# A change to a kernel

A Trainium2 kernel in Tile. Each change is traced through the code before it is run; then its result is given, and at the end why.

## The inputs

From the reference program:

~~~python
kernel_name = 'mk_gnn_ffn_d4_gnn_r32_202eb6'
~~~

The reference program's inputs, by name, type and shape:

~~~text
x: float32 [3125, 256]
src: int32 [50000]
dst: int32 [50000]
L0_gnn_W: float32 [256, 256]
L0_gnn_att_src: float32 [4, 64]
L0_gnn_att_dst: float32 [4, 64]
L0_gnn_bias: float32 [256]
L0_ffn_router_w: float32 [8, 256]
L0_ffn_w1: float32 [8, 256, 256]
L0_ffn_b1: float32 [8, 256]
L0_ffn_w2: float32 [8, 256, 256]
L0_ffn_b2: float32 [8, 256]
L1_gnn_W1: float32 [256, 256]
L1_gnn_a1_src: float32 [4, 64]
L1_gnn_a1_dst: float32 [4, 64]
L1_gnn_W2: float32 [256, 256]
L1_gnn_a2_src: float32 [1, 256]
L1_gnn_a2_dst: float32 [1, 256]
L1_ffn_U_i: float32 [256, 256]
L1_ffn_V_i: float32 [256, 256]
L1_ffn_b_i: float32 [256]
L1_ffn_U_f: float32 [256, 256]
L1_ffn_V_f: float32 [256, 256]
L1_ffn_b_f: float32 [256]
L1_ffn_U_c: float32 [256, 256]
L1_ffn_V_c: float32 [256, 256]
L1_ffn_b_c: float32 [256]
L1_ffn_U_o: float32 [256, 256]
L1_ffn_V_o: float32 [256, 256]
L1_ffn_b_o: float32 [256]
L2_gnn_W1: float32 [256, 256]
L2_gnn_b1: float32 [256]
L2_gnn_W2: float32 [256, 256]
L2_gnn_b2: float32 [256]
L2_gnn_W3: float32 [256, 256]
L2_gnn_b3: float32 [256]
L2_ffn_Wr: float32 [256, 8]
L2_ffn_br: float32 [8]
L2_ffn_ln_g: float32 [8, 256]
L2_ffn_ln_b: float32 [8, 256]
L2_ffn_W1: float32 [8, 256, 1024]
L2_ffn_b1: float32 [8, 1024]
L2_ffn_W2: float32 [8, 1024, 256]
L2_ffn_b2: float32 [8, 256]
L3_gnn_W: float32 [256, 256]
L3_ffn_Wg: float32 [256, 8]
L3_ffn_bg: float32 [8]
L3_ffn_W1: float32 [8, 256, 512]
L3_ffn_b1: float32 [8, 512]
L3_ffn_W2: float32 [8, 512, 256]
L3_ffn_b2: float32 [8, 256]
~~~

## The kernel

This version passes the check below. Parts that the changes do not touch are left out, as marked.

~~~python
from contextlib import ExitStack
import concourse.bass as bass
import concourse.tile as tile
from concourse import mybir
from concourse.ap import dram_disjoint_views
from concourse._compat import with_exitstack
from concourse.masks import make_identity
F32 = mybir.dt.float32
I32 = mybir.dt.int32
BF16 = mybir.dt.bfloat16
FP16 = mybir.dt.float16
AF = mybir.ActivationFunctionType
ALU = mybir.AluOpType
AX = mybir.AxisListType
PSUM = bass.MemoryType.PSUM
DRAM = bass.MemoryType.DRAM
P = 128
N = 3125
NT = 25
NP = NT * P
LAST = N - (NT - 1) * P
D = 256
KD = D // P
NH, HC = 4, 64
E = 8
EP, ET = 125, 400
DUMP = NP * NP
GRP = 5
WIN, HALF = 16, 100
CAP, RUN, PICK = 384, 32, 25
# ... lines 31 to 37 stand in the diff
EACH = NP + P
FOUR = 4
SLOTS = (2 * N + E * (P - 1)) // P
# ... lines 41 to 46 stand in the diff
NEG = -1.0e30
# ... lines 48 to 56 stand in the diff
        self.tc, self.nc, self.w, self.out = tc, tc.nc, w, out
        nc = tc.nc
        const = ctx.enter_context(tc.tile_pool(name="const", bufs=1))
        dram = ctx.enter_context(tc.tile_pool(name="dram", bufs=1, space=DRAM))
        self.x = const.tile([P, NT, D], F32, name="x")
        self.ident = const.tile([P, P], F32, name="ident")
        make_identity(nc, self.ident)
        self.ones = const.tile([P, P], F32, name="ones")
# ... lines 65 to 71 stand in the diff
        nc.vector.memset(self.real, 1.0)
        nc.vector.tensor_reduce(self.real[:, NT - 1 :], self.ident[:, 0:LAST], AX.X, ALU.add)
        self.slots = dram.tile([E * EACH, D + 1], F32, name="slots")
        self.results = dram.tile([2 * NP + SLOTS * P, D], F32, name="results")
        self.after = const.tile([P, P], F32, name="after")
        nc.gpsimd.affine_select(
            out=self.after, in_=self.ones, compare_op=ALU.is_gt, fill=0.0, base=0,
            pattern=[[1, P]], channel_multiplier=-1,
        )
        self.from_ = const.tile([P, GROUPED, MANY], I32, name="from")
        self.within = const.tile([P, GROUPED, MANY], F32, name="within")
        self.places = const.tile([P, GROUP], F32, name="places")
        nc.gpsimd.iota(
            self.places, pattern=[[1, GROUP]], base=0, channel_multiplier=0,
            allow_small_or_imprecise_dtypes=True,
# ... lines 87 to 95 stand in the diff
        return ctx.enter_context(self.tc.tile_pool(name=name, bufs=bufs, **kw))
    def load(self, pool, name, shape, rearrange=None, **kw):
        t = pool.tile(shape, F32, name=name)
        src = self.w[name]
        self.nc.sync.dma_start(t, src.rearrange(rearrange, **kw) if rearrange else src)
        return t
    def load_matrix(self, pool, name, cols):
        return self.load(pool, name, [P, KD, cols], "(k p) o -> p k o", p=P)
    def load_row(self, pool, name, cols):
        t = pool.tile([P, cols], F32, name=name)
        self.nc.sync.dma_start(t, self.w[name].to_broadcast([P, cols]))
# ... lines 107 to 111 left out
        for t0 in range(0, NT - 1, 6):
# ... lines 113 to 125 left out
    def norm_stats(self, pool, src):
        nc, few = self.nc, 5
        made = []
# ... lines 129 to 152 left out
        nc, shape = self.nc, list(to.shape)
# ... lines 154 to 183 left out
        dram = self.pool(ctx, "tabdram", 1, space=DRAM)
# ... lines 185 to 193 left out
        def number(name, pattern, rows=P, to=None, channel=0):
# ... lines 195 to 238 left out
        for m, cut in ((HALF, slice(0, 2)), (GROUPED, slice(2, 3))):
# ... lines 240 to 246 left out
        rows = c.tile([HALF, 3, MANY], I32, name="rows")
# ... lines 248 to 289 left out
        self.found = keep.tile([GROUPED, 1], F32, name="found")
# ... lines 291 to 293 left out
        for of, to in ((source, self.from_), (rel, self.within)):
# ... lines 295 to 306 left out
        part = c.tile(sides, I32, name="part")
        low = c.tile(sides, F32, name="low")
        nc.vector.tensor_scalar(part, raw[:, :, :, 0], P - 1, None, op0=ALU.bitwise_and)
        nc.vector.tensor_copy(low, part)
        high = c.tile(sides, F32, name="high")
# ... lines 312 to 325 left out
        nc.vector.scalar_tensor_tensor(key, high, float(WIN), rel, op0=ALU.mult, op1=ALU.add)
# ... lines 327 to 330 left out
        for name, of in (("relt", rel), ("lowt", low), ("keyt", key)):
# ... lines 332 to 345 left out
    def count_degrees(self, ctx, c):
# ... lines 347 to 349 left out
        odd = relt.rearrange("p (q two) j -> p q two j", two=2)[:, :, 1, :]
        out = c.tile([P, HALF, TILES], FP16, name="outside")
        nc.vector.tensor_scalar(out, odd, 0.0, float(WIN), op0=ALU.is_ge, op1=ALU.mult)
        nc.vector.tensor_add(odd, odd, out)
        pd = one.tile([P, 512], F32, name="pd")
        quarter = HALF // 10
        four = [P, quarter, 2 * WIN, 2 * TILES]
        pairs = relt.rearrange("p (q two) j -> p q (two j)", two=2)
        def some(q0):
# ... lines 359 to 363 left out
            for q in range(q0, q0 + quarter):
                t, r = divmod(q, 4)
                for j in range(2 * TILES):
                    nc.tensor.matmul(
                        pd[r * 32 : (r + 1) * 32, t : t + 1], hot[:, q - q0, :, j], self.ones16,
                        start=(j == 0), stop=(j == 2 * TILES - 1), tile_position=(0, r * 32),
# ... lines 370 to 394 stand in the diff
        for t0, n in spans(4):
            pr = psum.tile([P, 512], F32, name="tp")
            for j in range(n):
                nc.tensor.transpose(
                    pr[:, j * P : (j + 1) * P],
                    col[:, t0 + j : t0 + j + 1].to_broadcast([P, P]), self.ident,
                )
            nc.scalar.copy(to[:, t0 * P : (t0 + n) * P], pr[:, : n * P])
    def table(self, keep):
        nc = self.nc
        with ExitStack() as ctx:
# ... lines 406 to 409 left out
            out = self.pool(ctx, "tabout", 2)
            keys = NT * WIN
            few, two = 8, 2
# ... lines 413 to 419 stand in the diff
                        lo = lows.tile(four, BF16, name="lo")
                        of = self.lowt[:, w : w + few, :]
                        nc.vector.tensor_tensor(
                            lo, of.rearrange("p (q two) j -> p q (two j)", two=two).unsqueeze(2)
# ... lines 424 to 467 left out
            before = c.tile([P, P], F32, name="before")
# ... lines 469 to 519 left out
    def degrees(self, ctx, c, wk, di):
# ... lines 521 to 528 left out
        parts = []
        for name, op, value in (
            ("tile", ALU.logical_shift_right, 7), ("row", ALU.bitwise_and, P - 1)
        ):
            nc.vector.tensor_scalar(half, di, value, None, op0=op)
            part = c.tile([EP, ET], F32, name=name)
            nc.vector.tensor_copy(part, half)
            parts.append(part)
        pd = psum.tile([P, 512], F32, name="pd")
        eight = 8
        for t0 in range(0, ET, eight):
            hot = []
            for part, size in zip(parts, (NT, P)):
                three = [EP, eight, size]
                to = wk.tile(three, BF16, name=f"hot{size}")
                nc.vector.tensor_tensor(
                    to, iota[:EP, :size].unsqueeze(1).to_broadcast(three),
                    part[:, t0 : t0 + eight].unsqueeze(2).to_broadcast(three), op=ALU.is_equal,
                )
                hot.append(to)
            for i in range(eight):
                nc.tensor.matmul(
                    pd[:, :NT], hot[1][:, i, :], hot[0][:, i, :],
                    start=(t0 + i == 0), stop=(t0 + i == ET - 1),
                )
        nc.vector.tensor_scalar(self.deg, pd[:, :NT], 1.0, None, op0=ALU.add)
    def table_columns(self, pool, t0, n, width, loops, few=GRP):
        nc = self.nc
# ... lines 557 to 563 stand in the diff
            for t in range(t0, t0 + n):
                if loops and s <= t < s + m:
                    own = c[:, t - s, (t - t0) * P : (t - t0 + 1) * P]
                    nc.vector.tensor_add(own, own, self.ident)
            groups.append(c)
# ... lines 569 to 576 stand in the diff
        nc.sync.dma_start(wt[:, :, :D], self.w[name].rearrange("(k p) o -> p k o", p=P))
        for i, a in enumerate(att):
# ... lines 579 to 584 left out
            nc.vector.tensor_reduce(
                wt[:, :, D + i * nh : D + (i + 1) * nh], prod, AX.X, ALU.add
            )
        return wt
    def values(self, psum, xt, wt, hv, t):
        ph = psum.tile([P, 512], F32, name="tp")
        cols = wt.shape[-1]
        self.product(ph[:, :cols], xt, wt)
        self.nc.scalar.copy(hv[:, t, :], ph[:, :cols])
    def prepare(self, pool, psum, name, nh, hv):
# ... lines 595 to 597 left out
        most = pool.tile([P, nh], F32, name=name + "most")
# ... lines 599 to 605 left out
        pm = psum.tile([P, 512], F32, name="tp")
# ... lines 607 to 620 left out
        for t0, n in spans(5):
# ... lines 622 to 629 left out
        wide, two = 4, min(nh, 2)
        cpool = self.pool(ctx, name + "c", 5)
# ... lines 632 to 646 left out
        for i, (t0, n) in enumerate(chunks):
# ... lines 648 to 670 left out
        for piece in rest:
# ... lines 672 to 675 left out
        low = pool.tile([P, NT, nh], F32, name=name + "low")
        nc.vector.tensor_scalar(low, den, TINY, None, op0=ALU.is_gt)
        nc.vector.tensor_scalar(low, low, -1.0, 1.0, op0=ALU.mult, op1=ALU.add)
        nc.vector.tensor_mul(low, low, need.unsqueeze(2).to_broadcast([P, NT, nh]))
        count = pool.tile([P, 1], F32, name=name + "count")
# ... lines 681 to 684 left out
    def attend4(self, ctx, name, psum, hv, prepared, loops, need, flag, done, ready=None):
# ... lines 686 to 689 left out
        accp = self.pool(ctx, name + "acc", 2, space=PSUM)
# ... lines 691 to 761 left out
        accp = self.pool(ctx, name + "acc", 6, space=PSUM)
# ... lines 763 to 766 left out
            return [accp.tile([P, 512], F32, name="acc") for j in range(n)]
# ... lines 768 to 784 left out
    def gnn0(self, experts):
        nc, x = self.nc, self.x
        with ExitStack() as ctx:
# ... lines 788 to 792 left out
            with ExitStack() as inner:
# ... lines 794 to 800 left out
                work = self.pool(early, "tabwork", 1)
# ... lines 802 to 806 left out
                nc.sync.dma_start(self.results[2 * NP : 2 * NP + P, :], z[:, :D])
                nc.sync.dma_start(self.slots[0:P, :], z)
                stats = self.norm_stats(pc, x)
                xts = {}
                def turn(t):
                    xn = pw.tile([P, D], F32, name="xn")
                    self.normed(xn, x, stats, t)
                    xts[t] = pw.tile([P, KD, P], F32, name="xt")
                    xts["normed"] = nc.vector.scalar_tensor_tensor(
                        x[:, t, :], x[:, t, :], -1.0, xn, op0=ALU.add, op1=ALU.add
                    ).ins
                    return self.transposed(psum, xts[t], xn)
                self.in_line(turn, lambda t: self.values(psum, xts[t], wt, hv, t))
                self.edges_by_column(work, keep, xts["normed"], *edges)
                prepared = self.prepare(prep, psum, "g0a", NH, hv)
# ... lines 822 to 828 stand in the diff
                    nc.scalar.mul(rows[:, h, :], num[:, h, :], inv[:, h : h + 1])
                r = rows.rearrange("p h c -> p (h c)")
                nc.vector.tensor_add(r, r, bias)
                grown = wk.tile([P, D], F32, name="grown")
                nc.scalar.activation(grown, r, AF.Exp)
                nc.scalar.activation(r, r, AF.Relu)
                nc.vector.tensor_add(x[:, t, :], x[:, t, :], r)
                nc.vector.scalar_tensor_tensor(
                    x[:, t, :], grown, 1.0, x[:, t, :], op0=ALU.min, op1=ALU.add
                )
            with ExitStack() as inner:
                psum = self.pool(inner, "g0aps", 2, space=PSUM)
                self.attend4(
                    inner, "g0a", psum, hv, prepared, True, self.real, 1, done, experts.front
                )
                experts.plan(self.pool(inner, "g0plan", 1))
# ... lines 845 to 870 left out
                        xts[t] = pw.tile([P, KD, P], F32, name="xt")
# ... lines 872 to 875 left out
                    rows = wk.tile([P, NH, HC], F32, name="rows")
# ... lines 877 to 887 left out
            def done(t, num, inv):
                nc.vector.scalar_tensor_tensor(
                    x[:, t, :], num, inv, x[:, t, :], op0=ALU.mult, op1=ALU.add
                )
# ... lines 892 to 896 left out
        ph = psum.tile([P, 512], F32, name="tp")
# ... lines 898 to 901 left out
        for a, to in ((att[0], a_src), (att[1], a_dst)):
# ... lines 903 to 912 left out
        wide = 3
        cw = wide * P
        cpool = self.pool(ctx, name + "c", 6)
        one = self.pool(ctx, name + "one", 1)
        two = self.pool(ctx, name + "two", 2)
        accp = self.pool(ctx, name + "acc", 1, space=PSUM)
        psum = self.pool(ctx, name + "ps", 3, space=PSUM)
        for t0, n in spans(wide):
# ... lines 921 to 997 left out
                rows = two.tile([P, NH, HC], F32, name="rows")
# ... lines 999 to 1024 left out
                    xt = pw.tile([P, KD, P], F32, name="xt")
# ... lines 1026 to 1028 left out
            def done(t, rows):
                r = rows.rearrange("p h c -> p (h c)")
                nc.vector.tensor_add(r, r, bias)
                neg = wk.tile([P, D], F32, name="neg")
                nc.vector.tensor_scalar(neg, r, 0.0, None, op0=ALU.min)
                nc.scalar.activation(neg, neg, AF.Exp)
                nc.vector.tensor_scalar(r, r, 0.0, -1.0, op0=ALU.max, op1=ALU.add)
                nc.vector.tensor_add(r, r, neg)
                nc.vector.tensor_add(x[:, t, :], x[:, t, :], r)
            self.attend(ctx, "gen_g0a", NH, True, hv, scores, done)
    def gnn1_general(self):
        nc, x = self.nc, self.x
        with ExitStack() as ctx:
# ... lines 1042 to 1046 left out
            with ExitStack() as first:
                c1 = self.pool(first, "gen_g1const1", 1)
                hv1, scores1 = self.layer_tiles(c1, "gen_g1a", NH)
                with ExitStack() as inner:
# ... lines 1051 to 1056 left out
                    for t in range(NT):
                        xn = pw.tile([P, D], F32, name="xn")
                        self.normed(xn, x, stats, t)
                        xt = pw.tile([P, KD, P], F32, name="xt")
                        self.transposed(psum, xt, xn)
                        self.project(pw, psum, xt, t, wt, att, NH, hv1, scores1)
                psum2 = self.pool(first, "gen_g1ps2", 1, space=PSUM)
                def between(t, rows):
                    r = rows.rearrange("p h c -> p (h c)")
                    nc.vector.tensor_scalar(r, r, 0.0, None, op0=ALU.max)
                    xt = wk.tile([P, KD, P], F32, name="ht")
                    self.transposed(psum2, xt, r)
                    self.project(wk, psum2, xt, t, wt2, att2, 1, hv2, scores2)
                self.attend(first, "gen_g1a", NH, False, hv1, scores1, between)
            def done(t, rows):
                nc.vector.tensor_add(
                    x[:, t, :], x[:, t, :], rows.rearrange("p h c -> p (h c)")
                )
            self.attend(ctx, "gen_g1b", 1, False, hv2, scores2, done)
    def convolve(self, cpool, accp, loops, hs, done, apart=None):
# ... lines 1077 to 1105 stand in the diff
        step, waiting = 0, []
        def later(t0, n):
            for lag, piece in ready(t0, n):
                waiting.append((step + lag, piece))
            waiting.sort(key=lambda entry: entry[0])
        if apart:
            apart.later = later
        for t0 in range(0, dense, wide):
# ... lines 1114 to 1140 stand in the diff
        with ExitStack() as ctx:
            c = self.pool(ctx, name + "const", 1)
            last = self.pool(ctx, name + "hs", 1)
            cpool = self.pool(ctx, name + "c", 3)
# ... lines 1145 to 1156 stand in the diff
            disc = c.tile([P, NT], F32, name="disc")
            if loops:
# ... lines 1159 to 1178 stand in the diff
                xts[t] = wk.tile([P, KD, P], F32, name="xt")
                if bias is not None:
                    nc.vector.tensor_add(x[:, t, :], x[:, t, :], bias)
                return self.transposed(psum, xts[t], xn)
# ... lines 1183 to 1201 stand in the diff
                    for f in range(KD):
# ... lines 1203 to 1211 stand in the diff
                    pt = psum.tile([P, 512], F32, name="tp")
                    xt = wk.tile([P, KD, P], F32, name="xt")
                    for k in range(KD):
                        cut = slice(k * P, (k + 1) * P)
                        nc.tensor.transpose(pt[:, cut], agg[:, cut], self.ident)
# ... lines 1217 to 1255 stand in the diff
        J = D // Q
        W = NG * J
        G, L = GROUPS, CHUNK
        T = G * R * L
        with ExitStack() as ctx:
            c = self.pool(ctx, name + "const", 1)
            us = self.load(c, "lstm_u", [P, KD, Q, W], "(k p) q g j -> p k q (g j)", p=P)
            vs = self.load(c, "lstm_v", [P, KD, Q, W], "p k q g j -> p k q (g j)")
# ... lines 1264 to 1268 left out
            for t, first, rest in ((us, 0.5, 1.0), (vs, 0.25, 0.5)):
                for cut, factor in ((slice(0, 2 * J), first), (slice(2 * J, W), rest)):
# ... lines 1271 to 1280 left out
            def quarters(pz, stationary, moving, start, stop):
                for q in range(Q):
                    s = stationary[q] if isinstance(stationary, list) else stationary
                    m = moving if len(moving.shape) == 2 else moving[:, q, :]
                    made = nc.tensor.matmul(
# ... lines 1286 to 1289 left out
            with ExitStack() as inner:
                wk = self.pool(inner, name + "projwork", 3)
                xt = self.pool(inner, name + "projx", 1).tile([P, KD, NP], F32, name="xt")
# ... lines 1293 to 1384 left out
                last = wk.tile([P, 1], F32, name="last")
# ... lines 1386 to 1393 left out
                count = wk.tile([P, 1], F32, name="count")
# ... lines 1395 to 1408 left out
                    po = psum.tile([P, 512], F32, name="po")
# ... lines 1410 to 1417 left out
class Gathered:
    def __init__(self, net, places, rows, hs, loops, start, each, delay, whole, done):
        self.net, self.rows, self.hs, self.loops, self.done = net, rows, hs, loops, done
# ... lines 1421 to 1442 left out
    def upto(self, share):
        while self.next < NT and (
            self.delay + (self.next + 1 - self.start) * self.each <= share * self.whole
        ):
            self.tile(self.next)
            self.next += 1
    def tile(self, t):
        net, nc = self.net, self.net.nc
        four = [P, QUAD * MANY, GROUP]
        hot = self.hots.tile(four, F32, name="hot")
        w = (t - APART) * QUAD
        within = net.within[:, w : w + QUAD, :].rearrange("p g j -> p (g j)")
        nc.vector.tensor_tensor(
            hot, within.unsqueeze(2).to_broadcast(four),
            net.places.unsqueeze(1).to_broadcast(four), op=ALU.is_equal,
# ... lines 1458 to 1467 stand in the diff
                n = base + j * QUAD + g
                nc.tensor.matmul(
                    acc[g * GROUP : (g + 1) * GROUP, :D], hot[:, g * MANY + j, :], self.got[n],
                    start=(j == 0 and not self.loops), stop=(j == MANY - 1),
                    tile_position=(0, g * GROUP), skip_group_check=True,
                )
                self.fetch(n + 1 + BEHIND)
        self.done(t, acc[:, :D])
class Experts:
    def __init__(self, net, ctx, name, hid, router, w1, b1, w2, b2, bias=None, gain=None,
                 shift=None, keep_tokens=False, weighted=True, store=False,
                 few=2):
        self.net, self.nc, self.tc, self.name, self.hid = net, net.nc, net.tc, name, hid
# ... lines 1481 to 1483 left out
        self.ctx, self.few, self.mats = ctx, few, [None, None]
# ... lines 1485 to 1496 left out
        self.upto = c.tile([P, E], F32, name="upto")
# ... lines 1498 to 1520 left out
        for i, (each, base) in enumerate(((FOUR, 0), (P // FOUR, 0), (P // FOUR, P))):
# ... lines 1522 to 1533 left out
            if i == 0:
                self.spare = c.tile([P, 1], F32, name="spare")
                nc.vector.tensor_mul(number, mine, self.first)
                nc.vector.tensor_reduce(self.spare, number, AX.X, ALU.add)
# ... lines 1538 to 1545 left out
    def begin(self, ctx):
        self.wk = self.net.pool(ctx, self.name + "front", 2)
        self.big = self.net.pool(ctx, self.name + "frontrows", 4 // self.few)
        self.nc.vector.tensor_copy(self.upto, self.first)
        self.sent = 0
    def open_weights(self, which):
        nc, size = self.nc, 2 * self.hid
# ... lines 1553 to 1563 stand in the diff
        nc, n = self.nc, len(src)
        mv = self.wk.tile([P, self.few, 2], F32, name="mv")
        for j, x in enumerate(src):
# ... lines 1567 to 1569 left out
        rstd = self.wk.tile([P, self.few], F32, name="rstd")
        if self.few == 2:
# ... lines 1572 to 1575 left out
        for j, x in enumerate(src):
# ... lines 1577 to 1579 left out
    def front(self, psum, t0, n):
        nc, net, wk, x = self.nc, self.net, self.wk, self.net.x
        few = self.few
        ts = slice(t0, t0 + n)
        src = [x[:, t, :] for t in range(t0, t0 + n)]
        got = {}
        def norm():
            rows = got["rows"] = self.big.tile([P, few, 2, D + 1], F32, name="rows")
# ... lines 1588 to 1647 left out
            nc.vector.tensor_copy(got["rows"][:, :n, :, D], self.rows_to[:, ts, :])
# ... lines 1649 to 1654 left out
            end = wk.tile([P, 3], F32, name="end")
            nc.vector.tensor_reduce(end, ends, AX.X, ALU.add)
            block = wk.tile([P, 3], I32, name="block")
# ... lines 1658 to 1675 left out
                zeros = self.big.tile([P, few, 2, D + 1], F32, name="rows")
# ... lines 1677 to 1702 left out
        count = pool.tile([P, E], F32, name="count")
# ... lines 1704 to 1707 left out
        tiles = pool.tile([P, E], F32, name="tiles")
        nc.vector.tensor_copy(tiles, whole)
        last = pool.tile([P, E], F32, name="last")
# ... lines 1711 to 1719 left out
        experts = pool.tile([P, E], F32, name="experts")
# ... lines 1721 to 1739 left out
        left = pool.tile([P, SLOTS], F32, name="left")
# ... lines 1741 to 1745 left out
        nc.vector.tensor_scalar(self.valid, left, self.place, None, op0=ALU.is_gt)
# ... lines 1747 to 1759 left out
        nc.vector.tensor_scalar(start, start, float(P), None, op0=ALU.mult)
# ... lines 1761 to 1766 left out
    def weights(self, pool):
# ... lines 1768 to 1782 left out
        for r in range(2):
# ... lines 1784 to 1788 left out
            nc.vector.tensor_reduce(share[:, :, r], mine, AX.X, ALU.add)
# ... lines 1790 to 1792 left out
    def run(self, planned=False):
        nc, net, tc, x = self.nc, self.net, self.tc, self.net.x
        hid = self.hid
        nhc = hid // P
        wide = min(hid, 512)
# ... lines 1798 to 1804 stand in the diff
            share, comb = self.share, self.sel
            inner = ctx.enter_context(ExitStack())
            xp = net.pool(inner, self.name + "x", 4)
            wk = net.pool(inner, self.name + "work", 2)
# ... lines 1809 to 1813 left out
            def load(i):
                e = nc.values_load(
                    self.regs[0:1, i, 0:1], SP_ONLY, min_val=0, max_val=E - 1,
                    skip_runtime_bounds_check_because="clamped on the chip",
                )
                at = nc.values_load(
                    self.regs[0:1, i, 2:3], SP_ONLY, min_val=0, max_val=E * EACH - P,
                    skip_runtime_bounds_check_because="clamped on the chip",
                )
                rows = xp.tile([P, D + 1], F32, name="slots")
                nc.sync.dma_start(rows, net.slots[bass.ds(at, P), :])
                par = xp.tile([P, pcols], F32, name="par")
                nc.sync.dma_start(
                    par, self.params[bass.ds(e, 1), :, :].rearrange("e p c -> (e p) c")
                )
                state[i] = {"rows": rows, "par": par}
            def turn(i):
                st = state[i]
                xt = st["xt"] = wk.tile([P, KD, P], F32, name="xt")
                pt = psum.tile([P, 512], F32, name="tp")
                for k in range(KD):
# ... lines 1835 to 1837 left out
                    part = pt[:, k * P : (k + 1) * P]
# ... lines 1839 to 1846 left out
                to = st["to"] = wk.tile([P, 1], I32, name="to")
# ... lines 1848 to 1860 left out
                    ph = psh.tile([P, 512], F32, name="ph")
# ... lines 1862 to 1883 left out
                py = psy.tile([P, 512], F32, name="py")
# ... lines 1885 to 1899 left out
                ct = wk.tile([E, P], F32, name="ct")
# ... lines 1901 to 1944 left out
def last_blocks(net, name):
    with ExitStack() as part:
        f2 = Experts(
            net, part, "f2" + name, 1024, "L2_ffn_Wr", "L2_ffn_W1", "L2_ffn_b1", "L2_ffn_W2",
            "L2_ffn_b2", bias="L2_ffn_br", gain="L2_ffn_ln_g", shift="L2_ffn_ln_b",
        )
        net.gcn(
            "g2" + name, [f"L2_gnn_W{i}" for i in (1, 2, 3)], [f"L2_gnn_b{i}" for i in (1, 2, 3)],
            True, f2, gather=not name,
        )
        f2.run()
    with ExitStack() as part:
        f3 = Experts(
            net, part, "f3" + name, 512, "L3_ffn_Wg", "L3_ffn_W1", "L3_ffn_b1", "L3_ffn_W2",
            "L3_ffn_b2", bias="L3_ffn_bg", weighted=False, store=True,
        )
# ... lines 1961 to 1966 stand in the diff
    with ExitStack() as part:
        f0 = first_experts(net, part, "f0general")
        net.gnn0_general()
        with ExitStack() as ctx:
            psum = net.pool(ctx, "gen_f0ps", 2, space=PSUM)
            f0.begin(ctx)
# ... lines 1973 to 1979 stand in the diff
    last_blocks(net, "general")
@with_exitstack
def gnn_ffn_kernel(ctx: ExitStack, tc: tile.TileContext, w, out: bass.AP):
    net = Net(ctx, tc, w, out)
    nc = tc.nc
    with ExitStack() as part:
        f0 = first_experts(net, part, "f0")
        net.gnn0(f0)
        f0.run(planned=True)
# ... lines 1989 to 1991 left out
    with ExitStack() as part:
        c = net.pool(part, "last", 1)
        total = c.tile([1, 1], F32, name="total")
        nc.vector.tensor_reduce(total, net.flags, AX.X, ALU.add)
# ... lines 1996 to 2018 left out
    for name, parts in (
        ("f0", ["L0_ffn_b1"]), ("f2", ["L2_ffn_b1", "L2_ffn_ln_g", "L2_ffn_ln_b"]),
        ("f3", ["L3_ffn_b1"]),
    ):
# ... lines 2023 to 2025 left out
    for part, to in (("U", "lstm_u"), ("V", "lstm_v"), ("b", "lstm_b")):
# ... lines 2027 to 2050 left out
~~~

## The check

Each version is built for the chip and then run in the instruction-level simulator with its race detector on. The run must end, and the outputs must be finite and agree with the reference within bounds. A version can fail by a data race, a semaphore race, a deadlock, NaN or inf, wrong values, a read of memory that it has not written, or a refusal by the build. The simulator fills memory that was never written with NaN and refuses most reads of bytes that still belong to an earlier tile. Tile gives a tile its slot at its first write; tiles of one tag take their slots in the order in which the code first writes them, while other ready work may be reordered; a deadlock over slots is found when the kernel is built. The race detector takes semaphore waits and drains, with what follows from them, as order. Queue order serves between TensorE's matmuls and transposes, except in the row-tile case below; on another engine it does not order a compute instruction's write after an earlier compute instruction's read, whatever the distance. It also counts as data races, when nothing orders them, two engines on one PSUM bank and 32-partition quadrant, reads included; two matmuls from different row tiles of one tiling mode into one bank and quadrant; and two Pool instructions in which different Q7 cores both read or both write the same 16 partitions, the cores being counted from each operand's start partition. A wait on an engine's compute instruction covers its earlier compute instructions. Most reads of SBUF or PSUM bytes last written under another tensor's name are refused, padding included.

## Change 1, to the kernel above

~~~diff
--- before.py
+++ after.py
@@ -31,7 +31,7 @@
 TILES = CAP // P
 GROUP, MANY = 32, 5
 QUAD = P // GROUP
-APART = 16
+APART = 18
 GROUPED = (NT - APART) * QUAD
 BEHIND = 22
 RUNS = -(-(EP * ET // RUN + 1 + (MANY - 1) * (P // RUN)) // 16) * 16
@@ -41,6 +41,7 @@
 PE_ONLY, SP_ONLY = (mybir.EngineType.PE,), (mybir.EngineType.SP,)
 GROUPS, CHUNK = 2, 49
 ROUNDS = 5
+PARTS = 3
 SKIP = 20
 TOL = 2.0**-16
 EPS = 1e-5
@@ -48,9 +49,9 @@
 TINY = 1e-25
 def spans(width):
     return [(t, min(width, NT - t)) for t in range(0, NT, width)]
-def even_spans(width):
-    count = -(-NT // width)
-    cuts = [-(-NT * i // count) for i in range(count + 1)]
+def even_spans(width, tiles=NT):
+    count = -(-tiles // width)
+    cuts = [-(-tiles * i // count) for i in range(count + 1)]
     return [(a, b - a) for a, b in zip(cuts, cuts[1:])]
 class Net:
     def __init__(self, ctx, tc, w, out):
@@ -65,7 +66,7 @@
         nc.vector.memset(self.ones, 1.0)
         self.expo = const.tile([P, NT], F32, name="expo")
         nc.vector.memset(self.expo, -0.5)
-        self.flags = const.tile([1, 6], F32, name="flags")
+        self.flags = const.tile([1, 7], F32, name="flags")
         nc.vector.memset(self.flags, 0.0)
         self.deg = const.tile([P, NT], F32, name="deg")
         self.real = const.tile([P, NT], F32, name="real")
@@ -87,9 +88,14 @@
         )
         self.rows = [dram.tile([NP, D], F32, name=f"rows{i}") for i in range(4)]
         self.ct = dram.tile([DUMP + P, 1], F32, name="ct")
+        self.ct16 = dram.tile([DUMP, 1], BF16, name="ct16")
+        self.ident16 = const.tile([P, P], BF16, name="ident16")
+        nc.vector.tensor_copy(self.ident16, self.ident)
         self.slot_views = dram_disjoint_views(self.slots, 8)
         self.result_views = dram_disjoint_views(self.results, 4)
-        self.ctm = self.ct[0:DUMP, :].rearrange("(t p d) o -> p t (d o)", p=P, d=NP)
+        self.use_table(self.ct16)
+    def use_table(self, of):
+        self.ctm = of[0:DUMP, :].rearrange("(t p d) o -> p t (d o)", p=P, d=NP)
     def pool(self, ctx, name, bufs, **kw):
         if "space" not in kw:
             kw["reuse_waits"] = "tile"
@@ -370,25 +376,29 @@
                     )
         def sums():
             nc.vector.tensor_scalar(self.deg, pd[:, :NT], 1.0, None, op0=ALU.add)
-            matched = c.tile([P, 2], F32, name="matched")
+            matched = c.tile([P, 3], F32, name="matched")
+            most = c.tile([P, NT], F32, name="most")
+            nc.vector.tensor_scalar(most, pd[:, :NT], 256.0, None, op0=ALU.is_gt)
+            nc.vector.tensor_reduce(matched[:, 2:3], most, AX.X, ALU.add)
             nc.vector.tensor_reduce(matched[:, 0:1], pd[:, :NT], AX.X, ALU.add)
             nc.vector.tensor_reduce(matched[:, 1:2], pd[:, APART:NT], AX.X, ALU.add)
             pm = one.tile([P, 512], F32, name="pm")
-            for i in range(2):
+            for i in range(3):
                 nc.tensor.matmul(
                     pm[:1, i : i + 1], matched[:, i : i + 1], self.ones[:, 0:1],
                     start=True, stop=True,
                 )
             nc.tensor.matmul(
-                pm[:1, 2:3], self.found, self.ones[:GROUPED, 0:1], start=True, stop=True
+                pm[:1, 3:4], self.found, self.ones[:GROUPED, 0:1], start=True, stop=True
             )
             nc.vector.tensor_scalar(
                 self.flags[:, 0:1], pm[:1, :1], -1.0, float(EP * ET), op0=ALU.mult, op1=ALU.add
             )
             left = self.flags[:, 5:6]
-            nc.vector.tensor_copy(left, pm[:1, 2:3])
+            nc.vector.tensor_copy(left, pm[:1, 3:4])
             nc.vector.tensor_sub(left, pm[:1, 1:2], left)
             nc.vector.tensor_scalar(left, left, 0.0, None, op0=ALU.max)
+            nc.vector.tensor_copy(self.flags[:, 6:7], pm[:1, 2:3])
         return [lambda q0=q0: some(q0) for q0 in range(0, HALF, quarter)] + [sums]
     def on_all_partitions(self, to, col, psum):
         nc = self.nc
@@ -413,7 +423,7 @@
             block = 3 * P // WIN
             for w0 in range(0, 2 * HALF, block):
                 n = min(block, 2 * HALF - w0)
-                cols = out.tile([P, NT, block * WIN], F32, name="cols")
+                cols = out.tile([P, NT, block * WIN], BF16, name="cols")
                 for w in range(w0, w0 + n):
                     if w % few == 0:
                         four = [P, few // two, P, two * TILES]
@@ -557,7 +567,7 @@
         groups = []
         for s in range(0, NT, few):
             m = min(few, NT - s)
-            c = pool.tile([P, few * width], F32, name="c").rearrange("p (s d) -> p s d", s=few)
+            c = pool.tile([P, few * width], self.ctm.dtype, name="c").rearrange("p (s d) -> p s d", s=few)
             nc.sync.dma_start(
                 c[:, :m, : n * P], self.ctm[:, s : s + m, t0 * P : (t0 + n) * P]
             )
@@ -569,8 +579,23 @@
         return [groups[s // few][:, s % few, : n * P] for s in range(NT)]
     def put_rows(self, to, src, t0, n):
         self.nc.scalar.dma_start(
-            to[t0 * P : (t0 + n) * P, :].rearrange("(t p) d -> p t d", p=P), src[:, t0 : t0 + n, :]
-        )
+            to[t0 * P : (t0 + n) * P, :].rearrange("(t p) d -> p t d", p=P), src[:, :n, :]
+        )
+    def parted(self, pool, to, src, t0, n):
+        nc = self.nc
+        for j in range(0, n, 3):
+            m = min(3, n - j)
+            high, mid, low = [to[:, t0 + j : t0 + j + m, i, :] for i in range(PARTS)]
+            left = pool.tile([P, 3, D], F32, name="left")[:, :m, :]
+            nc.vector.tensor_copy(high, src[:, j : j + m, :])
+            nc.vector.tensor_sub(left, src[:, j : j + m, :], high)
+            nc.vector.tensor_copy(mid, left)
+            nc.vector.tensor_sub(low, left, mid)
+    @staticmethod
+    def parts(hs, s):
+        return [hs[:, s, i, :] for i in range(PARTS)] if len(hs.shape) == 4 else [hs[:, s, :]]
+    def unit(self, hs):
+        return self.ident16 if len(hs.shape) == 4 else self.ident
     def attention_weights(self, pool, name, att, nh):
         nc = self.nc
         wt = pool.tile([P, KD, D + 2 * nh], F32, name=name + "x")
@@ -822,7 +847,8 @@
                 early.close()
                 self.table(keep)
             experts.begin(ctx)
-            experts.open_weights(0)
+            for load in experts.open_weights(0):
+                load()
             def done(t, num, inv):
                 rows = wk.tile([P, NH, HC], F32, name="rows")
                 for h in range(NH):
@@ -1077,29 +1103,32 @@
         wide = 4
         dense = apart.start if apart else NT
         step = 0
-        for t0 in range(0, dense, wide):
-            n = min(wide, dense - t0)
+        for t0, n in even_spans(wide, dense):
             cols = self.table_columns(cpool, t0, n, wide * P, False)
             acc = [accp.tile([P, wide * P], F32, name=f"acc{f}") for f in range(KD)]
             for s in range(NT):
+                parts = self.parts(hs, s)
                 for f in range(KD):
-                    lhs = hs[:, s, f * P : (f + 1) * P]
-                    self.nc.tensor.matmul(
-                        acc[f][:, : n * P], lhs, cols[s], start=(s == 0), stop=(s == NT - 1)
-                    )
-                    if loops and t0 <= s < t0 + n:
-                        cut = slice((s - t0) * P, (s - t0 + 1) * P)
-                        self.nc.tensor.matmul(
-                            acc[f][:, cut], lhs, self.ident, start=False, stop=(s == NT - 1),
-                            skip_group_check=True,
+                    for i, part in enumerate(parts):
+                        lhs = part[:, f * P : (f + 1) * P]
+                        made = self.nc.tensor.matmul(
+                            acc[f][:, : n * P], lhs, cols[s], start=(s == 0 and i == 0),
+                            stop=(s == NT - 1), skip_group_check=True,
                         )
-                step += 1
+                        if loops and t0 <= s < t0 + n:
+                            cut = slice((s - t0) * P, (s - t0 + 1) * P)
+                            self.nc.tensor.matmul(
+                                acc[f][:, cut], lhs, self.unit(hs), start=False,
+                                stop=(s == NT - 1), skip_group_check=True,
+                            )
+                step += n
                 if apart:
-                    apart.upto(step / (dense / wide * NT))
+                    with self.tc.issue_after(made.ins):
+                        apart.upto(step / (dense * NT))
             done(t0, n, acc)
         if apart:
             apart.upto(2)
-    def convolve_rows(self, cpool, accp, loops, hs, done, ready, apart=None):
+    def convolve_rows(self, cpool, accp, loops, hs, done, ready, loads, apart=None):
         nc = self.nc
         wide = 2
         dense = apart.start if apart else NT
@@ -1114,27 +1143,40 @@
             n = min(wide, dense - t0)
             cols = self.table_columns(cpool, t0, n, wide * P, False, few=4 * GRP // wide)
             acc = [accp.tile([P, 4 * P], F32, name=f"acc{t}") for t in range(n)]
+            def add(t, lhs, s, start=False, stop=False):
+                if len(hs.shape) == 3:
+                    return nc.tensor.matmul(
+                        acc[t][:, :D], lhs, hs[:, s, :], start=start, stop=stop
+                    )
+                nc.tensor.matmul(
+                    acc[t], lhs, hs[:, s, 0:2, :].rearrange("p i d -> p (i d)"), start=start,
+                    stop=stop, skip_group_check=True,
+                )
+                return nc.tensor.matmul(
+                    acc[t][:, D:], lhs, hs[:, s, 2, :], start=False, stop=stop,
+                    skip_group_check=True,
+                )
             for s in range(NT):
                 for t in range(n):
-                    nc.tensor.matmul(
-                        acc[t][:, :D], cols[s][:, t * P : (t + 1) * P], hs[:, s, :],
-                        start=(s == 0), stop=(s == NT - 1 and not loops),
+                    made = add(
+                        t, cols[s][:, t * P : (t + 1) * P], s, s == 0, s == NT - 1 and not loops
                     )
                 step += 1
                 if apart:
-                    apart.upto(step / (-(-dense // wide) * NT))
+                    with self.tc.issue_after(made.ins):
+                        apart.upto(step / (-(-dense // wide) * NT))
+                while loads and loads[0][0] <= step:
+                    loads.pop(0)[1]()
                 while waiting and waiting[0][0] <= step:
                     waiting.pop(0)[1]()
             for t in range(n):
                 if loops:
-                    nc.tensor.matmul(
-                        acc[t][:, :D], self.ident, hs[:, t0 + t, :], start=False, stop=True
-                    )
-                done(t0 + t, acc[t][:, :D])
+                    add(t, self.unit(hs), t0 + t, stop=True)
+                done(t0 + t, [acc[t][:, i * D : (i + 1) * D] for i in range(len(hs.shape) - 2)])
             later(t0, n)
         if apart:
             apart.upto(2)
-        for _, piece in waiting:
+        for _, piece in loads + waiting:
             piece()
     def gcn(self, name, weights, biases, loops, experts, gather=True):
         nc, x = self.nc, self.x
@@ -1145,12 +1187,14 @@
             accp = self.pool(ctx, name + "acc", 2, space=PSUM)
             psum = self.pool(ctx, name + "ps", 3, space=PSUM)
             places = Gathered.pools(self, ctx, name) if gather else None
+            shape, kind = ([P, NT, PARTS, D], BF16) if gather else ([P, NT, D], F32)
             experts.begin(ctx)
             inner = ctx.enter_context(ExitStack())
-            wk = self.pool(inner, name + "work", 4)
+            wk = self.pool(inner, name + "work", 3)
+            fresh = self.pool(inner, name + "fresh", 1)
             if len(weights) > 1:
                 other = self.pool(inner, name + "hs2", 1)
-                aggs = self.pool(inner, name + "agg", 2)
+                aggs = self.pool(inner, name + "agg", 1)
             wts = [self.load_matrix(c, w, D) for w in weights]
             bs = [self.load(c, b, [P, KD]) for b in biases[:-1]]
             bias = self.load_row(c, biases[-1], D) if biases else None
@@ -1159,20 +1203,23 @@
                 nc.gpsimd.tensor_tensor(disc, self.deg, self.expo, op=ALU.pow)
                 dis = other.tile([P, NP], F32, name="dis")
             else:
-                experts.open_weights(0)
-                experts.open_weights(1)
                 some = c.tile([P, NT], F32, name="some")
                 nc.vector.tensor_scalar(some, self.deg, -1.0, 0.0, op0=ALU.add, op1=ALU.is_gt)
                 nc.vector.tensor_scalar(disc, self.deg, -1.0, 1.0, op0=ALU.add, op1=ALU.max)
                 nc.gpsimd.tensor_tensor(disc, disc, self.expo, op=ALU.pow)
                 nc.vector.tensor_mul(disc, disc, some)
             stats = self.norm_stats(c, x)
-            hs = last.tile([P, NT, D], F32, name="hs")
+            hs = last.tile(shape, kind, name="hs")
             rows = list(self.rows) if loops else self.rows[3:]
             xts = {}
-            def put(src, t0, n):
-                if gather:
-                    self.put_rows(rows[0], src, t0, n)
+            def rows_of(to, t0, n):
+                if not gather:
+                    return to[:, t0 : t0 + n, :], lambda: None
+                new = fresh.tile([P, 5, D], F32, name="new")[:, :n, :]
+                def end():
+                    self.put_rows(rows[0], new, t0, n)
+                    self.parted(fresh, to, new, t0, n)
+                return new, end
             def turn(t):
                 xn = wk.tile([P, D], F32, name="xn")
                 self.normed(xn, x, stats, t)
@@ -1183,19 +1230,22 @@
             def use(t):
                 ph = psum.tile([P, 512], F32, name="tp")
                 self.product(ph[:, :D], xts[t], wts[0])
-                nc.scalar.mul(hs[:, t, :], ph[:, :D], disc[:, t : t + 1])
+                if t % 5 == 0:
+                    xts["new"] = rows_of(hs, t, 5)
+                new, end = xts["new"]
+                nc.scalar.mul(new[:, t % 5, :], ph[:, :D], disc[:, t : t + 1])
                 if t % 5 == 4:
-                    put(hs, t - 4, 5)
+                    end()
             self.in_line(turn, use)
             if loops:
                 self.on_all_partitions(dis, disc, psum)
             for i in range(len(weights) - 1):
-                after = (other, last)[i].tile([P, NT, D], F32, name="hs")
+                after = (other, last)[i].tile(shape, kind, name="hs")
                 source = rows.pop(0)
-                def next_layer(t, xt, i=i, after=after):
+                def next_layer(t, xt, to, i=i):
                     po = psum.tile([P, 512], F32, name="tp")
                     self.product(po[:, :D], xt, wts[i + 1])
-                    nc.scalar.mul(after[:, t, :], po[:, :D], disc[:, t : t + 1])
+                    nc.scalar.mul(to, po[:, :D], disc[:, t : t + 1])
                 def done(t0, n, acc, i=i, after=after, next_layer=next_layer):
                     w = n * P
                     agg = aggs.tile([P, KD, 4 * P], F32, name="agg")
@@ -1203,9 +1253,10 @@
                         a = agg[:, f, :w]
                         nc.vector.tensor_mul(a, acc[f][:, :w], dis[:, t0 * P : t0 * P + w])
                         nc.scalar.activation(a, a, AF.Relu, bias=bs[i][:, f : f + 1])
+                    new, end = rows_of(after, t0, n)
                     for j in range(n):
-                        next_layer(t0 + j, agg[:, :, j * P : (j + 1) * P])
-                    put(after, t0, n)
+                        next_layer(t0 + j, agg[:, :, j * P : (j + 1) * P], new[:, j, :])
+                    end()
                 def done_apart(t, acc, i=i, after=after, next_layer=next_layer):
                     agg = wk.tile([P, D], F32, name="xn")
                     nc.scalar.mul(agg, acc, disc[:, t : t + 1])
@@ -1217,39 +1268,45 @@
                         nc.scalar.activation(
                             xt[:, k, :], pt[:, cut], AF.Relu, bias=bs[i][:, k : k + 1]
                         )
-                    next_layer(t, xt)
-                    put(after, t, 1)
+                    new, end = rows_of(after, t, 1)
+                    next_layer(t, xt, new[:, 0, :])
+                    end()
                 apart = (
                     Gathered(
                         self, places, source, hs, loops, APART + 1 - i, 25.1, 36.0 - 24.0 * i,
-                        245.0 + 8.0 * (1 - i), done_apart,
+                        205.0, done_apart,
                     )
                     if gather else None
                 )
                 self.convolve(cpool, accp, loops, hs, done, apart)
                 hs = after
             inner.close()
-            if loops:
-                experts.open_weights(0)
-            def add(t, acc):
-                nc.vector.scalar_tensor_tensor(
-                    x[:, t, :], acc, disc[:, t : t + 1], x[:, t, :], op0=ALU.mult, op1=ALU.add
-                )
+            loads = experts.open_weights(0)
+            if not loops:
+                loads += experts.open_weights(1)
+            loads = [(5 + i * 180 // len(loads), load) for i, load in enumerate(loads)]
+            def add(t, accs):
+                for acc in accs:
+                    nc.vector.scalar_tensor_tensor(
+                        x[:, t, :], acc, disc[:, t : t + 1], x[:, t, :],
+                        op0=ALU.mult, op1=ALU.add,
+                    )
             def ready(t0, n):
                 pieces = experts.front(psum, t0, n)
                 lags = [1] + [9 + 2 * j for j in range(n)] + [14, 18]
                 return zip(lags + [21] * (len(pieces) - len(lags)), pieces)
             def add_apart(t, acc):
-                add(t, acc)
-                if t % 2 == 1 or t == NT - 1:
-                    apart.later(t - t % 2, t % 2 + 1)
+                add(t, [acc])
+                odd = (t - apart.start) % 2
+                if odd or t == NT - 1:
+                    apart.later(t - odd, odd + 1)
             apart = (
                 Gathered(
-                    self, places, rows[0], hs, loops, APART + 2, 33.0, 12.0, 270.0, add_apart
+                    self, places, rows[0], hs, loops, APART + 1, 33.0, 12.0, 250.0, add_apart
                 )
                 if gather else None
             )
-            self.convolve_rows(cpool, accp, loops, hs, add, ready, apart)
+            self.convolve_rows(cpool, accp, loops, hs, add, ready, loads, apart)
     def recurrence(self, name, general=False):
         nc, x = self.nc, self.x
         Q, R, NG = 4, 32, 3
@@ -1458,10 +1515,11 @@
         )
         acc = self.psum.tile([P, 512], F32, name="edgeacc")
         if self.loops:
-            nc.tensor.matmul(
-                acc[:, :D], net.ident, self.hs[:, t, :], start=True, stop=False,
-                skip_group_check=True,
-            )
+            for i, part in enumerate(net.parts(self.hs, t)):
+                nc.tensor.matmul(
+                    acc[:, :D], net.unit(self.hs), part, start=(i == 0), stop=False,
+                    skip_group_check=True,
+                )
         base = (t - self.start) * QUAD * MANY
         for j in range(MANY):
             for g in range(QUAD):
@@ -1553,11 +1611,13 @@
         with self.tc.using_default_side("right"):
             pool = self.net.pool(self.ctx, self.name + f"w{which}", 1)
             t = self.mats[which] = pool.tile([P, E * size], F32, name="w")
-        for e in range(E):
-            nc.sync.dma_start(
+        return [
+            lambda e=e: nc.sync.dma_start(
                 t[:, e * size : (e + 1) * size].rearrange("p (k o) -> p k o", k=size // self.cols(which)),
                 self.net.w[self.names[which]][e].rearrange("(k p) o -> p k o", p=P),
             )
+            for e in range(E)
+        ]
     def cols(self, which):
         return D if which else self.hid
     def normalized(self, src, dsts):
@@ -1798,7 +1858,8 @@
         pcols = self.params.shape[-1]
         with ExitStack() as ctx:
             if self.mats[1] is None:
-                self.open_weights(1)
+                for load in self.open_weights(1):
+                    load()
             if not planned:
                 self.plan(net.pool(ctx, self.name + "plan", 1))
             w1, w2 = self.mats
@@ -1961,6 +2022,7 @@
         net.gcn("g3" + name, ["L3_gnn_W"], [], False, f3, gather=not name)
         f3.run()
 def general(net):
+    net.use_table(net.ct)
     net.load_x()
     net.zero_table()
     net.build_table()
@@ -1973,7 +2035,8 @@
             for t0, n in spans(4):
                 for piece in f0.front(psum, t0, n):
                     piece()
-        f0.open_weights(0)
+        for load in f0.open_weights(0):
+            load()
         f0.run()
     net.gnn1_general()
     net.recurrence("gen_l", general=True)
~~~

### Trace

1. Inventory of the diff, in order.
   - `APART` 16→18, so `GROUPED` goes 36→28.
   - `PARTS = 3`; `even_spans` takes a tile count; `flags` becomes [1,7].
   - New DRAM `ct16` (BF16), new SBUF `ident16`; `ctm` views `ct16` through `use_table`.
   - `sums`: `matched` has 3 columns, new `most`, `pm` columns 0..3, flag 6.
   - `cols` in `table` and `c` in `table_columns` become BF16.
   - `put_rows` slices `src[:, :n]`; new `parted`, `parts`, `unit`.
   - `open_weights` returns closures; three callers run them at once.
   - `convolve`: even spans, parts loop, `issue_after`.
   - `convolve_rows`: `add`, `loads`, two-half `done`.
   - `gcn`: `hs` is [P,25,3,256] BF16, pool `fresh`, `work` 4→3, `agg` 2→1, new starts and rates.
   - `Gathered.tile`: identity matmul per part. `general` selects `ct`.

2. Spans. `even_spans(4, 19)`: count 5, cuts 0,4,8,12,16,19. For 18: 0,4,8,11,15,18. For 25: count 7, widths 3 or 4. All are at most 4, so `acc[f]` (512 fp32) and the five rows of `new` suffice. `step += n` over 25 sources ends at `dense * NT`, the divisor used.

3. Gathered starts. `APART + 1 - i` gives 19 and 18, the last stage 19; dense runs stop at the same `apart.start`. `w = (t - APART) * QUAD`: t=18 gives 0, t=24 gives 24..27, inside 28. Is any tile missed by `add_apart`? t=19: odd 0; t=20: `later(19, 2)`; then 21 and 23 as pairs, t=24 closing the last. The dense loop ends at t0=18 with n=1, `later(18, 1)`. Tiles 0..24 are each covered once. The set-up of `from_` and of `fetch` is left out; it is sized by `GROUPED` where printed.

4. `sums`. The loop writes `pm[:1, 0..2]`, `found` goes to 3:4 with K=28 on both operands. Readers: column 0 for flag 0, 3 and 1 for flag 5, 2 for flag 6. Does a later `start=True` in the bank destroy column 0? The Trainium skill states that first_mm clears written bits and not data, and nothing accumulates here. `most` and `matched[:, 2:3]` are written before the matmul. Flag 6 lies inside [1,7].

5. BF16 table. Counts up to 256 are exact in BF16, and a degree above 256 raises flag 6, which `total` sums over `net.flags`. Who writes `ct16`? The store of `cols` stands in lines left out; the view in use is `self.ctm`, and a BF16 `cols` matches its dtype. `own + ident` is legal with mixed inputs. How attention consumes these BF16 columns stands in lines left out; it remains a risk. In `general`, `use_table(net.ct)` precedes `zero_table`, so F32 returns there.

6. `parted`. For n=5: j=0, m=3; j=3, m=2. `high` is BF16(src), `left` = src − high in F32, `mid` = BF16(left), `low` = left − mid. Three 8-bit significands carry about 24 bits, so the values stay near fp32. Output slices are SBUF on VectorE, legal. `left` and `new` are written before read: `new[:, t % 5, :]` fills five rows before `end()` at t%5==4, and `done` fills n rows before `end()`.

7. One-slot `new`: can it deadlock? At t=5, the ScalarE multiply waits for the DMA of rows 0..4 and for the VectorE reads. Those depend only on multiplies already issued for t=0..4. `done_apart` makes its tile, writes it and calls `end()` without another `new` between. `agg` with one slot is released by `next_layer`'s matmuls, which need only `agg`, weights and a `tp` slot. No cycle is formed by printed lines. With `work` at 3, the lag of `in_line` is unseen, yet an earlier `use` does not need a later `xt`.

8. Row lists. `end` reads `rows[0]` when called: in projection this is the first source; after `source = rows.pop(0)` it is the next layer's. `put_rows` takes `src[:, :n]`, and both callers hand it `new`, starting at 0. All 25 tiles of each source are stored before Tile's dependency lets the gather read.

9. `convolve` matmuls. Stationary `part[:, f*P:(f+1)*P]` and `cols[s]` are both BF16. `start` holds only for s=0, i=0, separately in the banks of `acc0` and `acc1`. At s=0 with loops, the unit matmul follows part 0 with start False and adds; parts 1 and 2 follow. At s=24, `stop=True` comes three times per bank; last_mm has no observable effect, and `skip_group_check=True` is on each.

10. `convolve_rows`. First matmul: `hs[:, s, 0:2, :]`, 512 contiguous columns into one bank, start at s=0. Second: part 2 into `acc[t][:, D:]`, start False, onto columns whose bits were just set. Result: high in the left half, mid+low in the right. `range(len(hs.shape) - 2)` gives two slices, and `add` adds both to x. For the F32 path the shape has three dims, one slice. The self-loop also passes through `add`. For `add_apart`, `[acc]` is one full sum.

11. `Gathered.tile`. Parts 0,1,2 through `ident16`, start only on i=0, over four quadrants; then fp32 one-hot matmuls at column tiles with start False. For g3 without loops each quadrant's j=0 starts. Could two row tiles meet in a bank? Positions are `(0, g * GROUP)`, one row tile, so TensorE order serves.

12. `issue_after(made.ins)` ties later-traced TensorE instructions to an already traced one: edges point backwards in code order. `made` is bound in each loop, and `add` returns in both forms.

13. Loads. `loads` has 8 entries (16 for f3), steps 5 to about 174, below 250; leftovers run at the end. `lambda e=e` binds e; `t`, `size`, `which` are per call. `run` opens matrix 1 only if None. All slices of `w` are thus written before `run`.

14. Space. Two `hs` add 25.6 KB and `fresh` 8 KB; `c` saves 3×5 KB, `agg` 4 KB, `work` at least 2 KB: about +12 KB in g2's first phase, before the 64 KB weights are opened. g3 now opens its weights after `inner.close()`, so its early peak falls. The total cannot be formed from the printed lines. PSUM in gcn is unchanged: four `acc`, three `tp`, one `edgeacc`.

15. Weighing. No printed line yields a fault. The riskiest new access is the accumulation of the split parts in one bank, closed by `start=(s == 0 and i == 0)` and by the second `add` matmul following the 512-wide start. Residual doubt lies with attention's unseen use of BF16 columns and SBUF room. The forecast is a pass.

Verdict before the run: it passes the check (chance of passing: 77 in 100).

### Result

The version passed the check.

## Why change 1 passed

A near version produced NaN or inf:

~~~text
NonfiniteError: slots_76 has 3084 nan elements, 9.375%
~~~

From that version to this one:

~~~diff
--- before.py
+++ after.py
@@ -1298,6 +1298,7 @@
             def add_apart(t, acc):
                 add(t, [acc])
-                if t % 2 == 1 or t == NT - 1:
-                    apart.later(t - t % 2, t % 2 + 1)
+                odd = (t - apart.start) % 2
+                if odd or t == NT - 1:
+                    apart.later(t - odd, odd + 1)
             apart = (
                 Gathered(
~~~

It could most easily have broken in pairing the gathered tiles. `apart.start` is `APART + 1`, which is 19, so the dense spans of two end with `later(18, 1)`. The line `odd = (t - apart.start) % 2` counts from 19: `later` takes (19, 2), (21, 2) and (23, 2), and tiles 0 to 24 are each handed to `experts.front` once.

The near version paired by `t % 2`. At t=19 it called `later(18, 2)`, so tile 18 was handed over twice, 26 hand-overs for 25 tiles. By `self.delay` and `self.each`, tile 19 is due at (12 + 33) / 250 = 0.18, step 45 of 250, while the dense sum of tile 18 runs only in steps 226 to 250. The first hand-over therefore also came before that tile's update.

The message fits rows of `slots` never written: 3084 = 12 × 257 elements, where a row is D + 1 = 257, and 12 of 128 rows are 9.375%. The likely path is that the running expert counts or the closing zero rows no longer match the rows stored; those lines are left out. The rule, one hand-over per tile, comes from the code; the NaN elements come from the message, and the unwritten rows are inferred from them.

The passing kernel's even start, `APART + 2` = 18, made `t % 2` agree.

On a chip. No chip run of this version is shown, and a pass in the simulator leaves that open.

The trace in hindsight. The forecast was right. Step 3 decided it: the start of 19 against the pairing, each tile once.

Step 8 is false in "both callers hand it `new`": the printed code has one `put_rows` call, in `end`, reached from `use`, `done` and `done_apart`.

Step 13's "steps 5 to about 174" fits only the 16 entries: the last load is due at 173 for 16 and at 162 for 8, both below 250. Step 13 is false in "All slices of `w` are thus written before `run`": for f2, `gcn` opens only matrix 0, and `run` itself opens and loads matrix 1.

Step 15 put the greatest risk in the split-part accumulation; the near version broke in step 3's pairing. The pass settles, for the simulator, the doubts over BF16 columns in attention, SBUF room and one-slot `new`. Steps 3, 5, 7 and 14 rested partly on left-out lines.

To carry over. When a change moves the boundary between two ways of producing tiles, rerun the grouping arithmetic from the new start, especially its parity, and check that every tile reaches the consumer exactly once and only after its update.
